# A change to a kernel

A Trainium2 kernel in Tile. Each change is traced through the code before it is run; then its result is given, and at the end why.

## The inputs

The reference program's inputs, by name, type and shape:

~~~text
x: float32 [8, 256, 512]
ctx_2048: float32 [8, 256, 512]
mask_1x1xSxS2_fc1: float32 [1, 1, 256, 256]
mask_Bx1xSxS2_ff1: float32 [8, 1, 256, 256]
L0_xattn_w_q: float32 [512, 512]
L0_xattn_w_k: float32 [512, 512]
L0_xattn_w_v: float32 [512, 512]
L0_xattn_w_o: float32 [512, 512]
L0_xattn_alpha: float32 []
L1_xattn_Wqkv0: float32 [3072, 256]
L1_xattn_Wqkv1: float32 [3072, 256]
L1_xattn_Winj0: float32 [3072, 256]
L1_xattn_Winj1: float32 [3072, 256]
L1_xattn_Wo: float32 [256, 1024]
L1_xattn_bo: float32 [256]
L1_xattn_r_w_bias: float32 [16, 64]
L2_xattn_ln1_s: float32 [512]
L2_xattn_ln1_b: float32 [512]
L2_xattn_w_qkv: float32 [512, 1536]
L2_xattn_b_qkv: float32 [1536]
L2_xattn_w_ao: float32 [512, 512]
L2_xattn_b_ao: float32 [512]
L2_xattn_ln2_s: float32 [512]
L2_xattn_ln2_b: float32 [512]
L2_xattn_w_q: float32 [512, 512]
L2_xattn_b_q: float32 [512]
L2_xattn_w_kv: float32 [512, 1024]
L2_xattn_b_kv: float32 [1024]
L2_xattn_w_co: float32 [512, 512]
L2_xattn_b_co: float32 [512]
L2_xattn_ln3_s: float32 [512]
L2_xattn_ln3_b: float32 [512]
L2_xattn_w1: float32 [512, 2048]
L2_xattn_b1: float32 [2048]
L2_xattn_w2: float32 [2048, 512]
L2_xattn_b2: float32 [512]
L3_xattn_ln1_w: float32 [512]
L3_xattn_ln1_b: float32 [512]
L3_xattn_ln2_w: float32 [512]
L3_xattn_ln2_b: float32 [512]
L3_xattn_maa_x: float32 [512]
L3_xattn_maa_w1: float32 [512, 160]
L3_xattn_maa_w2: float32 [5, 32, 512]
L3_xattn_maa_stack: float32 [1, 5, 512]
L3_xattn_time_decay: float32 [512]
L3_xattn_td_w1: float32 [512, 64]
L3_xattn_td_w2: float32 [64, 512]
L3_xattn_u: float32 [32, 16, 1]
L3_xattn_Wr: float32 [512, 512]
L3_xattn_Wk: float32 [512, 512]
L3_xattn_Wv: float32 [512, 512]
L3_xattn_Wg: float32 [512, 512]
L3_xattn_Wo: float32 [512, 512]
L3_xattn_gn_w: float32 [512]
L3_xattn_gn_b: float32 [512]
L3_xattn_ffn_maa_k: float32 [512]
L3_xattn_ffn_maa_r: float32 [512]
L3_xattn_Wfk: float32 [512, 512]
L3_xattn_Wfr: float32 [512, 512]
L3_xattn_Wfv: float32 [512, 512]
~~~

## The kernel

This version passes the check below. Parts that the changes do not touch are left out, as marked.

~~~python
import math
from contextlib import ExitStack
from itertools import chain
import numpy as _np
import concourse.bass as bass
import concourse.tile as tile
from concourse import mybir
from concourse._compat import with_exitstack
from concourse.masks import make_identity
F32 = mybir.dt.float32
F32R = mybir.dt.float32r
AF = mybir.ActivationFunctionType
# ... lines 13 to 18 left out
H = 512
class K:
# ... lines 21 to 23 left out
    def hi(self, eng, dst, src):
        nc = self.nc
        if eng == "a":
            nc.scalar.copy(dst, src)
# ... lines 28 to 44 left out
def layer0(k, B, ident, xn, xT, cT, wq, wk, wv, woT, alpha, zout):
    tc, nc = k.tc, k.nc
    scale = 1.0 / math.sqrt(H)
    with ExitStack() as ctx:
# ... lines 49 to 54 left out
        with tc.tile_pool(name="l0s", bufs=2, reuse_waits="tile") as sp:
            for (a, b, dh, dl) in ((wk, wq, MTh, MTl), (wv, woT, WVh, WVl)):
                hl = []
                for nm, src in (("a", a), ("b", b)):
# ... lines 59 to 64 left out
                    hl.append((h_, l_))
# ... lines 66 to 132 left out
def layer1(k, B, ident, z, u, w, woT, bo, rwb, zout):
    tc, nc = k.tc, k.nc
    NP = 8
    NU = (B // 2) * NP
    ET = mybir.EngineType
    with ExitStack() as ctx:
# ... lines 139 to 142 left out
        rb = cp.tile([P, NP], F32, name="rb"); nc.sync.dma_start(rb, rwb)
# ... lines 144 to 149 left out
        with tc.tile_pool(name="l1zz", bufs=1, reuse_waits="tile") as zzp:
            zz = zzp.tile([64, 512], F32, name="zz")
            nc.vector.memset(zz, 0.0)
            for i in range(2):
                for bb in range(2):
                    for h in range(2):
                        r = 64 + 2 * bb + h
                        nc.scalar.copy(X2s[i][64:128, bb, h], zz)
# ... lines 158 to 170 left out
        U, A, posts = {}, {}, []
# ... lines 172 to 176 left out
        def acts(bp, q):
            d = A[bp]
            f, c = d["f", q], q % 2
            h_ = zp.tile([P, 2, 512], F32R, tag=f"{q}h", name="zh")
            l_ = zp.tile([P, 2, 512], F32R, tag=f"{q}l", name="zl")
            k.split(h_, l_, f)
            d[q] = h_, l_
            if q == 0:
                d["acc"] = ap_.tile([P, 2, 2, 512], F32, tag="acc", name="acc")
            if q < 2:
                nc.gpsimd.tensor_scalar(d["acc"][:, c], f, 1.0, bot[:, c:c + 1], ALU.mult, ALU.add)
        def weights(un, t, eng="pp"):
            wf = wp.tile([P, 2, 2, 2, P], F32, tag="wf", name="wf")
            nc.sync.dma_start(wf, w[un % NP, :, t])
            wh = wp.tile([P, 2, 2, 2, P], F32R, tag="wh", name="wh", bufs=3)
            wl = wp.tile([P, 2, 2, 2, P], F32R, tag="wl", name="wl", bufs=3)
            for i in range(2):
                k.split(wh[:, i], wl[:, i], wf[:, i], *eng)
            U.setdefault(un, {})["w", t] = wh, wl
        def gemm(un, t, i, part):
            d, a = U[un], A[un // NP]
            hs = slice(i * SH, i * SH + SH)
            if part == 0:
                d["g"] = pg.tile([P, 2, SH], F32, tag="g", name="g")
            ps = d["g"]
            wh, wl = d["w", t]
            for q in (2 * part, 2 * part + 1):
                ah, al = (x[:, :, hs] for x in a[q])
                lh, ll = (x[:, i, q // 2, q % 2] for x in (wh, wl))
                nc.tensor.matmul(ps, lh, ah, start=(q == 0), stop=False)
                nc.tensor.matmul(ps, lh, al, start=False, stop=False)
                nc.tensor.matmul(ps, ll, ah, start=False, stop=(q == 3))
            if part == 0:
                return
            if i == 0:
                if t == 0:
                    d["X1"], d["X2"] = xp.tile([P, 2, 2, 512], F32R, tag="X1", name="X1"), X2s[un % 2]
                elif t == 1:
                    d["K1"], d["K2"] = xp.tile([P, 2, 2, 512], F32R, tag="K1", name="K1"), K2s[un % 2]
                else:
                    d["VT"] = vp.tile([P, 2, 512], F32, tag="VT", name="VT", bufs=1)
            bias = lambda h: rb[h * 64:h * 64 + 64, un % NP:un % NP + 1]
            def act():
                if t == 2:
                    nc.scalar.copy(d["VT"][:, :, hs], ps)
                for h in range(2 if t < 2 else 0):
                    src = ps[h * 64:h * 64 + 64]
                    if t == 0:
                        nc.scalar.activation(d["X1"][0:64, :, h, hs], src, AF.Identity, bias=bias(h))
                    else:
                        nc.scalar.copy(d["K1"][0:64, :, h, hs], src)
            def rest():
                for h in range(2):
                    src = ps[h * 64:h * 64 + 64]
                    if t == 0:
                        nc.vector.scalar_tensor_tensor(d["X1"][64:128, :, h, hs], src, bias(h), d["X1"][0:64, :, h, hs].bitcast(F32), ALU.add, ALU.subtract)
                    else:
                        nc.vector.tensor_tensor(d["K2"][0:64, :, h, hs], src, d["K1"][0:64, :, h, hs].bitcast(F32), ALU.subtract)
                if i == 1:
                    a_, b_ = (d["X2"][0:64], d["X1"][0:64]) if t == 0 else (d["K1"][64:128], d["K1"][0:64])
                    for bb in range(2):
                        k.hi("p", a_[:, bb], b_[:, bb].bitcast(F32))
            posts.append((act, rest if t < 2 else None))
        def turn_v(un, bb):
            d = U[un]
            ps = pg.tile([P, 4, P], F32, tag="g", name="g")
            for j in range(4):
                nc.tensor.transpose(ps[:, j], d["VT"][:, bb, j * P:j * P + P], ident)
            v = d["V", bb] = vp.tile([P, 4, P], F32, tag="V", name="V")
            posts.append((lambda: nc.scalar.copy(v, ps), None))
        def row_max(un, m):
            d = U[un]
            bb, h, it = m // 2 % 2, m % 2, m // 4
            if m == 0:
                d["mc"] = sm.tile([P, 4, 4], F32, name="mc")
            ps = p_s.tile([P, 512], F32, tag="s", name="s")
            nc.tensor.matmul(ps, d["X1"][:, bb, h, it * P:it * P + P], d["K1"][:, bb, h], start=True, stop=True)
            nc.vector.tensor_reduce(d["mc"][:, it, 2 * bb + h:2 * bb + h + 1], ps, AX.X, ALU.max)
        def max_rows(un):
            d = U[un]
# ... lines 257 to 267 stand in the diff
            js = slice(j * P, j * P + P)
            if h == 0:
                d["P", s // 2] = ppl.tile([P, 2, 512], F32, tag="P", name="Pt")
            ps = p_t.tile([P, 512], F32, tag="t", name="t")
            nc.tensor.matmul(ps, d["K1"][:, bb, h, js], d["X1"][:, bb, h], start=True, stop=False)
            nc.tensor.matmul(ps, d["K2"][:, bb, h, js], d["X2"][:, bb, h], start=False, stop=True)
            nc.scalar.activation(d["P", s // 2][:, h], ps, AF.Exp, scale=0.125)
        def pv(un, g):
            d = U[un]
            bb, j = divmod(g, 4)
            if j == 0:
                d["pav"] = p_a.tile([P, 512], F32, tag="av", name="pav")
            pav, Pt = d["pav"], d["P", g]
            for h in range(2):
                nc.tensor.matmul(pav[h * 64:h * 64 + 64], d["V", bb][:, j, h * 64:h * 64 + 64], Pt[:, h], start=(j == 0), stop=(j == 3))
            if j == 1:
                d["Q", bb] = ppl.tile([P, 2, 512], F32, tag="Q", name="Q", bufs=2)
                nc.vector.tensor_tensor(d["Q", bb], d["P", g - 1], Pt, ALU.add)
            elif j > 1:
                nc.vector.tensor_tensor(d["Q", bb], d["Q", bb], Pt, ALU.add)
            if j == 3:
                av = d["av", bb] = ap_.tile([P, 512], F32, tag="av", name="av", bufs=3)
                posts.append((lambda: nc.scalar.copy(av, pav), None))
        def wo_split(un):
            wof = wp.tile([P, SH], F32, tag="wof", name="wof", bufs=1)
            nc.sync.dma_start(wof, woT[:, un % NP])
            wo = U[un]["wo"] = [wp.tile([P, SH], F32R, tag=n, name=n) for n in ("woh", "wol")]
            k.split(*wo, wof, "p", "p")
        def sums(un):
            d = U[un]
            ps = pg.tile([P, 512], F32, tag="g", name="psum")
            for i in range(4):
                nc.tensor.matmul(ps[32 * i:32 * i + 32], ones[:, :32], d["Q", i // 2][:, i % 2], start=True, stop=True, tile_position=(0, 32 * i))
            def spread():
                ss = ap_.tile([P, 512], F32, tag="av", name="ss", bufs=3)
                nc.scalar.copy(ss, ps)
                d1 = dp.tile([4, 512], F32, tag="d1", name="d1")
                for i in range(4):
                    nc.sync.dma_start(d1[i:i + 1], ss[32 * i:32 * i + 1])
                rr = sm.tile([P, 16], F32, tag="rr", name="rr")
                nc.sync.dma_start(rr, d1.rearrange("r (q c) -> (r q) c", c=16))
                d["rr"] = rr
            posts.append((spread, None))
        def sums2(un):
            d = U[un]
            r2 = sm.tile([P, 16], F32, tag="r2", name="r2")
            nc.vector.reciprocal(r2, d["rr"])
            d2 = dp.tile([4, 512], F32, tag="d2", name="d2")
            nc.sync.dma_start(d2.rearrange("r (q c) -> (r q) c", c=16), r2)
            for bb in range(2):
                r_ = d["r", bb] = ap_.tile([P, 512], F32, tag="rb", name="rb_")
                for h in range(2):
                    nc.sync.dma_start(r_[64 * h:64 * h + 64], d2[2 * bb + h:2 * bb + h + 1].broadcast_to((64, 512)))
        def sums_now(un, bb):
            d = U[un]
            ps = p_s.tile([P, 8], F32, tag="s", name="sc")
            for h in range(2):
                for it in range(4):
                    nc.tensor.matmul(ps[:, 4 * h + it:4 * h + it + 1], d["Q", bb][:, h, it * P:it * P + P], ones[:, 0:1], start=True, stop=True)
            r = sm.tile([P, 8], F32, tag="r2", name="r2")
            nc.vector.reciprocal(r, ps)
            D = ppl.tile([P, 2, 512], F32, tag="P", name="D")
            for h in range(2):
                for it in range(4):
                    nc.vector.tensor_scalar(D[:, h, it * P:it * P + P], ident, r[:, 4 * h + it:4 * h + it + 1], None, ALU.mult)
            pr = d["r", bb] = p_t.tile([P, 512], F32, tag="t", name="pr")
            for h in range(2):
                nc.tensor.matmul(pr[64 * h:64 * h + 64], ones[:, :64], D[:, h], start=True, stop=True)
        def heads(un, bb, eng="pp"):
            d = U[un]
            an = d["av", bb]
            nc.vector.tensor_tensor(an, an, d["r", bb], ALU.mult)
            d["a", bb] = [ap_.tile([P, 512], F32R, tag=n, name=n, bufs=1) for n in ("ah", "al")]
            k.split(*d["a", bb], an, *eng)
        def outproj(un, bb, ot):
            d = U[un]
            acc = A[un // NP]["acc"]
            po = pg.tile([P, 512], F32, tag="g", name="po")
            os_ = slice(ot * P, ot * P + P)
            k.mm3(po, [(d["wo"][0][:, os_], d["wo"][1][:, os_], *d["a", bb])])
            posts.append((lambda: nc.vector.tensor_tensor(acc[:, ot, bb], acc[:, ot, bb], po, ALU.add), None))
        def centre(bp, bb):
            d = A[bp]
            acc = d["acc"]
            ps = pg.tile([P, 512], F32, tag="g", name="mu")
            for ot in range(2):
                nc.tensor.matmul(ps, mean, acc[:, ot, bb], start=(ot == 0), stop=(ot == 1))
            s = d["sq", bb] = ppl.tile([P, 2, 512], F32, tag="P", name="sq")
            def post():
                for ot in range(2):
                    x = acc[:, ot, bb]
                    nc.vector.tensor_tensor(x, x, ps, ALU.subtract)
                    nc.scalar.activation(s[:, ot], x, AF.Square)
            posts.append((None, post))
        def variance(bp, bb):
            d = A[bp]
            ps = pg.tile([P, 4], F32, tag="g", name="va")
            for it in range(4):
                for ot in range(2):
                    nc.tensor.matmul(ps[:, it:it + 1], d["sq", bb][:, ot, it * P:it * P + P], mean[:, 0:1], start=(ot == 0), stop=(ot == 1))
            if bb == 0:
                d["va"] = sm.tile([P, 8], F32, tag="va", name="va", bufs=1)
            posts.append((None, lambda: nc.vector.tensor_copy(d["va"][:, 4 * bb:4 * bb + 4], ps)))
        def deviation(bp):
            va = A[bp]["va"]
            nc.scalar.activation(va, va, AF.Sqrt, bias=k.eps)
            nc.vector.reciprocal(va, va)
        def normed(bp, bb):
            d = A[bp]
            D = ppl.tile([P, 2, 4, P], F32, tag="P", name="D")[:, 0]
            for it in range(4):
                nc.vector.tensor_scalar(D[:, it], ident, d["va"][:, 4 * bb + it:4 * bb + it + 1], None, ALU.mult)
            ps = pg.tile([P, 4, P], F32, tag="g", name="rs")
            nc.tensor.matmul(ps, ones, D, start=True, stop=True)
            def post():
                for ot in range(2):
                    x = d["acc"][:, ot, bb]
                    nc.vector.tensor_tensor(x, x, ps.rearrange("p q c -> p (q c)"), ALU.mult)
                nc.scalar.dma_start(zout[2 * bp + bb].rearrange("(t p) l -> p t l", p=P), d["acc"][:, :, bb])
            posts.append((None, post))
        E(tc.manual_schedule(engines={ET.PE, ET.DVE, ET.Pool, ET.Activation}))
        for q in range(4):
            raw(0, q)
            acts(0, q)
        for t in (1, 0, 2):
            weights(0, t, "ap" if t == 2 else "av")
        for un in range(-1, NU + 1):
            cur, nxt, prv = 0 <= un < NU, un + 1 < NU, un >= 1
            end, last = un == NU, un == NU - 1
            bp = (un - 2) // NP
            done = un >= 2 and (un - 2) % NP == NP - 1 and not end
            for s in range(16):
                todo, posts = posts, []
# ... lines 401 to 428 stand in the diff
                        wo_split(un - 1)
                    if s == 6:
                        sums2(un - 1)
                    if s in (9, 12):
# ... lines 433 to 440 stand in the diff
                    if s in (5, 8):
                        variance(bp, s // 8)
                    if s == 10:
                        deviation(bp)
                    if s in (11, 13):
                        normed(bp, s // 13)
                if un + 2 < NU:
                    if s in (4, 8, 14):
                        weights(un + 2, {4: 1, 8: 0, 14: 2}[s])
                    if (un + 2) % NP == 0:
                        b1 = (un + 2) // NP
                        if s in (5, 6):
                            raw(b1, s - 5)
                        if s >= 13:
# ... lines 455 to 462 stand in the diff
                    if s == 10:
                        sums_now(un, 0)
                if end:
                    bp = NU // NP - 1
                    if s == 0:
                        heads(un - 1, 0, "av")
                        outproj(un - 1, 0, 0)
                        outproj(un - 1, 0, 1)
                    if s == 1:
                        sums_now(un - 1, 1)
                        heads(un - 1, 1, "av")
                        centre(bp, 0)
                    if s == 2:
                        outproj(un - 1, 1, 0)
                        outproj(un - 1, 1, 1)
                    if s == 3:
                        variance(bp, 0)
                        centre(bp, 1)
                    if s == 4:
                        variance(bp, 1)
                    if s == 5:
                        deviation(bp)
                        normed(bp, 0)
                        normed(bp, 1)
def ln_rows(k, pool, dst, src, n):
    nc = k.nc
    mv = pool.tile([P, n, 2], F32, tag="mv", name="mv")
    for i in range(n):
        st = pool.tile([P, 6], F32, tag="st", name="st")
        nc.vector.bn_stats(st, src[i])
        nc.vector.bn_aggr(mv[:, i], st)
    sd = pool.tile([P, n], F32, tag="sd", name="sd")
    nc.scalar.activation(sd, mv[:, :, 1], AF.Sqrt, bias=k.eps)
    rd = pool.tile([P, n], F32, tag="rd", name="rd")
    nc.vector.reciprocal(rd, sd)
    for i in range(n):
        nc.vector.tensor_scalar(dst[i], src[i], mv[:, i, 0:1], rd[:, i:i + 1], ALU.subtract, ALU.mult)
def attention(k, B, ident, xin, xout, wq, wk, wv, wo, bq, bk, bv, bo, lns, lnb, mask, kvT):
    tc, nc = k.tc, k.nc
    HD = 32
    scale = 1.0 / math.sqrt(HD)
    self_kv = kvT is None
    NB = B // 2
    with ExitStack() as ctx:
        E = ctx.enter_context
        cp = E(tc.tile_pool(name="atc", bufs=1, reuse_waits="tile"))
        xp = E(tc.tile_pool(name="atx", bufs=2, reuse_waits="tile"))
        qp = E(tc.tile_pool(name="atq", bufs=2, reuse_waits="tile"))
        sp = E(tc.tile_pool(name="atp", bufs=4, reuse_waits="tile"))
        sm = E(tc.tile_pool(name="atm", bufs=4, reuse_waits="tile"))
        pg = E(tc.tile_pool(name="atg", bufs=2, space=PSUM, reuse_waits="tile"))
        p_s = E(tc.tile_pool(name="ats", bufs=2, space=PSUM, reuse_waits="tile"))
        p_a = E(tc.tile_pool(name="ata", bufs=1, space=PSUM, reuse_waits="tile"))
        S, masks = {}, {}
        def load_in(bp):
            d = S[bp] = {}
            xi = d["xi"] = xp.tile([P, 4, H], F32, tag="xi", name="xi", bufs=1)
            for bb in range(2):
                nc.sync.dma_start(xi[:, 2 * bb:2 * bb + 2], xin[2 * bp + bb].rearrange("(t p) e -> p t e", p=P))
        def get_mask(b):
            key = b if mask.shape[0] > 1 else 0
            if key not in masks:
                n = 2 if mask.shape[0] > 1 else 1
                m = xp.tile([P, 2, SH], F32, tag="mk", name="mk", bufs=n)
                nc.sync.dma_start(m, mask[key].rearrange("(t p) j -> p t j", p=P))
                c = xp.tile([P, 2, SH], F32, tag="mc", name="mc", bufs=n)
                nc.gpsimd.tensor_scalar(c, m, 1.0, 10000.0, ALU.subtract, ALU.mult)
                masks[key] = (m, c)
            return masks[key]
        load_in(0)
        def col(nm, a):
            t = cp.tile([P, 4], F32, name=nm)
            nc.sync.dma_start(t, a)
            return t
        s_, b_, q_, k_, v_ = col("lns", lns), col("lnb", lnb), col("bq", bq), col("bk", bk), col("bv", bv)
        sq = cp.tile([P, 4], F32, name="sq")
        nc.vector.tensor_scalar(sq, s_, scale, None, ALU.mult)
        def weight(name, src, sc, bias):
            h_ = cp.tile([P, 4, H], F32R, name=name + "h")
            l_ = cp.tile([P, 4, H], F32R, name=name + "l")
# ... lines 543 to 545 left out
            for c0 in (0, 2):
                f = sp.tile([P, 2, H], F32, tag="T", name="wst")
                nc.sync.dma_start(f, s3[:, c0:c0 + 2])
                f2.append(f)
# ... lines 550 to 619 left out
        def value(bp, tk):
# ... lines 621 to 625 left out
            return lambda: nc.scalar.copy(V, ps), None
# ... lines 627 to 674 left out
        def flip(u, h2):
# ... lines 676 to 681 left out
            nc.scalar.copy(PT, Tp)
# ... lines 683 to 698 left out
        posts = []
        for n in range(-10, NS + 13):
            todo = []
            for f, _ in posts:
# ... lines 703 to 712 left out
            for _, f in posts:
                if f:
                    f()
            for bp in range(NB):
# ... lines 717 to 735 left out
                if not self_kv and -8 <= r < -4:
                    todo.append(load_kv(bp, r + 8))
                if r in (-6, -5):
                    todo += [turn(bp, 2 * (r + 6)), turn(bp, 2 * (r + 6) + 1)]
                if -4 <= r < 12 and r % 4 < 2:
                    todo.append(qk(bp, r // 4 + 1, "qk"[r % 4]))
                if r in (-2, -1, 2, 3):
                    todo.append(value(bp, {-2: 0, -1: 1, 2: 2, 3: 3}[r]))
                o = (20, 21, 22, 23) if last else (22, 23, 26, 27)
                if r + 2 in o:
                    todo.append(load_xr(bp, o.index(r + 2)))
                if r in o:
                    todo.append(outproj(bp, o.index(r)))
# ... lines 749 to 752 left out
            posts = todo
        for _, f in posts:
            f()
def mlp(k, B, ident, xin, xout, w1, b1, w2, b2, lns, lnb):
    tc, nc = k.tc, k.nc
    NB = B // 2
    with ExitStack() as ctx:
# ... lines 760 to 762 left out
        xp = E(tc.tile_pool(name="mlx", bufs=1, reuse_waits="tile"))
# ... lines 764 to 769 left out
        def load(dst, src):
# ... lines 771 to 775 left out
            q_.append(getattr(ins, "ins", ins))
# ... lines 777 to 797 left out
        load(b1t, b1)
# ... lines 799 to 817 left out
        for bp in range(NB):
# ... lines 819 to 827 left out
            for f in range(16):
# ... lines 829 to 837 left out
                prev.append((f, hh, hl))
# ... lines 839 to 867 left out
def layer3a(k, B, ident, xin, gout, oout, st0, s0, w):
    tc, nc = k.tc, k.nc
    with ExitStack() as ctx:
# ... lines 871 to 877 left out
        xp = E(tc.tile_pool(name="tmx", bufs=2, reuse_waits="tile"))
# ... lines 879 to 906 left out
        pm = const("pm", w["c_pm"])
        S, later = {}, []
        def mix(b, j):
# ... lines 910 to 912 left out
            for c2 in range(2):
# ... lines 914 to 918 left out
                out.append(ps)
# ... lines 920 to 936 left out
        def keep(b, nm, n, j, c2):
            if c2 == 0:
                S[b][nm] = ap_.tile([P, 4, SH], F32, tag=nm, name=nm)
            nc.scalar.copy(S[b][nm][:, 2 * c2:2 * c2 + 2], project(b, n, j, c2))
        def proj(b, r):
# ... lines 942 to 958 left out
            elif r == -3:
# ... lines 960 to 967 left out
                for q, (o0, n) in enumerate(((0, 128), (128, 32))):
# ... lines 969 to 973 left out
                    d["xt"].append(t)
# ... lines 975 to 986 left out
            elif r == 1:
# ... lines 988 to 990 left out
                later.append((d["vv"].rearrange("(c p) t -> p c t", p=P), d["v"]))
# ... lines 992 to 1021 left out
            if r in (6, 7):
# ... lines 1023 to 1025 left out
                if r == 7:
                    later.append((gout[b].rearrange("(c p) t -> p c t", p=P), d["g"]))
        def load_A(b, c):
            A = S[b]["A", c] = bp_.tile([P, 16, SH], F32, tag="A", name="A", bufs=3)
# ... lines 1030 to 1032 left out
        def kv(b, c, q):
            A = S[b]["A", c][:, 8 * q:8 * q + 8]
            pmul(k, A, A, S[b]["k"][:, c].unsqueeze(1).broadcast_to((P, 8, SH)))
        def bonus(b, c):
            d = S[b]
            rw = d["rw", c] = p_r.tile([P, 2, SH], F32, tag="rw", name="rw")
            nc.scalar.copy(rw[:, 0], d["r"][:, c])
            nc.scalar.copy(rw[:, 1], d["w"][:, c])
# ... lines 1041 to 1045 left out
        def scan(b, c, q):
            d = S[b]
            A = d["A", c][:, 8 * q:8 * q + 8]
# ... lines 1049 to 1055 left out
        def reduce(b, c, q):
# ... lines 1057 to 1065 left out
            if q == 1:
                for g in range(4):
                    nc.tensor.matmul(po[32 * g:32 * g + 32], pm[:, g], cv, start=False, stop=True, tile_position=(0, 32 * g))
                oT = d["oT", c] = xp.tile([P, SH], F32, tag="oT", name="oT")
                nc.scalar.copy(oT, po)
        def store(b, c):
# ... lines 1072 to 1077 left out
            for it in range(2):
                nc.scalar.copy(on[:, it, c * P:c * P + P].rearrange("p (h m g) -> p h m g", h=8, m=4), pt[:, it].rearrange("p (g m h) -> p h m g", h=8, m=4))
            if c == 3:
                later.append((oout[b].rearrange("(t p) e -> p t e", p=P), on))
# ... lines 1082 to 1103 left out
def layer3b(k, B, ident, xin, gin, oin, xout, st0, w):
    tc, nc = k.tc, k.nc
    NB = B // 2
    with ExitStack() as ctx:
# ... lines 1108 to 1240 left out
        def weave(*gens):
            n = max(g[1] for g in gens)
            for i in range(n):
                for g, m in gens:
                    for _ in range((i + 1) * m // n - i * m // n):
                        next(g, None)
        weave((front(0), 8), (chain(*[weight(n) for n in ("Wfk", "Wfr", "Wfv")]), 9))
        for bp in range(NB):
            for _ in mixes(bp):
# ... lines 1250 to 1253 left out
def tile_kernel(ctx, tc, *aps):
# ... lines 1255 to 1275 left out
    mlp(k, B, ident, xs[3], xs[4], a["w1"], a["b1"], a["w2"], a["b2"], a["ln3_s"], a["ln3_b"])
    layer3a(k, B, ident, xs[4], gs, os_, a["st1"], a["s0"], a)
    layer3b(k, B, ident, xs[4], gs, os_, a["out"], a["st0"], a)
def _layouts(i):
# ... lines 1280 to 1290 left out
    d = {
# ... lines 1292 to 1295 left out
        "b1": cols(l2("b1")), "b2": row(l2("b2")), "b_ao": row(l2("b_ao")), "b_co": row(l2("b_co")),
# ... lines 1297 to 1319 left out
def kernel(**inputs):
# ... lines 1321 to 1327 left out
    for name, v in _layouts(inputs).items():
        v = _np.ascontiguousarray(v)
        arrays[f"in_{name}_dram"] = v
        _ORDER.append(name)
        args.append(nc.dram_tensor(f"in_{name}_dram", v.shape, _mybir.dt.from_np(v.dtype), kind="ExternalInput").ap())
    _ORDER.append("out")
    args.append(nc.dram_tensor("out_0_dram", (8, SH, H), F32, kind="ExternalOutput").ap())
# ... lines 1335 to 1338 left out
~~~

## The check

Each version is built for the chip and then run in the instruction-level simulator with its race detector on. The run must end, and the outputs must be finite and agree with the reference within bounds. A version can fail by a data race, a semaphore race, a deadlock, NaN or inf, wrong values, a read of memory that it has not written, or a refusal by the build. The simulator fills memory that was never written with NaN and refuses most reads of bytes that still belong to an earlier tile. Tile gives a tile its slot at its first write; tiles of one tag take their slots in the order in which the code first writes them, while other ready work may be reordered; a deadlock over slots is found when the kernel is built. The race detector takes semaphore waits and drains, with what follows from them, as order. Queue order serves between TensorE's matmuls and transposes, except in the row-tile case below; on another engine it does not order a compute instruction's write after an earlier compute instruction's read, whatever the distance. It also counts as data races, when nothing orders them, two engines on one PSUM bank and 32-partition quadrant, reads included; two matmuls from different row tiles of one tiling mode into one bank and quadrant; and two Pool instructions in which different Q7 cores both read or both write the same 16 partitions, the cores being counted from each operand's start partition. A wait on an engine's compute instruction covers its earlier compute instructions. Most reads of SBUF or PSUM bytes last written under another tensor's name are refused, padding included.

## Change 1, to the kernel above

~~~diff
--- before.py
+++ after.py
@@ -257,11 +257,9 @@
             pm = p_s.tile([4, 512], F32, tag="s", name="pm")
             for it in range(4):
                 nc.tensor.transpose(pm[:, it * P:it * P + P], d["mc"][:, it], ident)
-            def put():
-                for bb in range(2):
-                    for h in range(2):
-                        nc.scalar.copy(d["X2"][64:68, bb, h], pm)
-            posts.append((put, None))
+            for bb in range(2):
+                for h in range(2):
+                    nc.scalar.copy(d["X2"][64:68, bb, h], pm)
         def probs(un, s):
             d = U[un]
             bb, j, h = s // 8, s // 2 % 4, s % 2
@@ -401,28 +399,35 @@
                 for f, _ in todo:
                     if f:
                         f()
-                g = {0: (1, 0, 0), 1: (1, 0, 1), 2: (1, 1, 0), 3: (1, 1, 1), 4: (0, 0, 0), 5: (0, 0, 1), 6: (0, 1, 0), 7: (0, 1, 1),
+                if s < 7:
+                    for _, f in todo:
+                        if f:
+                            f()
+                if cur and s == 0:
+                    max_rows(un)
+                if nxt and s == 0:
+                    gemm(un + 1, 1, 0, 0)
+                    gemm(un + 1, 1, 0, 1)
+                if cur:
+                    if s in (0, 5):
+                        turn_v(un, s // 5)
+                    probs(un, s)
+                n = (1, 2, 1, 2, 2, 1, 2, 2, 1, 2)
+                if nxt and s >= 6:
+                    for m in range(sum(n[:s - 6]), sum(n[:s - 5])):
+                        row_max(un + 1, m)
+                g = {2: (1, 1, 0), 3: (1, 1, 1), 4: (0, 0, 0), 5: (0, 0, 1), 6: (0, 1, 0), 7: (0, 1, 1),
                      9: (2, 0, 0), 10: (2, 0, 1), 12: (2, 1, 0), 13: (2, 1, 1)}.get(s) if nxt else None
-                if g and s == 0:
+                if g:
                     gemm(un + 1, *g)
-                if cur:
-                    probs(un, s)
-                    if s == 2:
-                        turn_v(un, 1)
-                if nxt and 7 <= s < 15:
-                    row_max(un + 1, 2 * (s - 7))
-                    row_max(un + 1, 2 * (s - 7) + 1)
-                if g and s:
-                    gemm(un + 1, *g)
-                if nxt and s == 15:
-                    turn_v(un + 1, 0)
                 if prv and s == 0:
                     pv(un - 1, 7)
                 if cur and s >= 2 and s % 2 == 0:
                     pv(un, s // 2 - 1)
-                for _, f in todo:
-                    if f:
-                        f()
+                if s >= 7:
+                    for _, f in todo:
+                        if f:
+                            f()
                 if prv and not end:
                     if s == 1:
                         sums(un - 1)
@@ -433,8 +438,6 @@
                         heads(un - 1, s // 12)
                     if s in (11, 12, 14, 15):
                         outproj(un - 1, s // 14, s % 2 if s > 12 else s - 11)
-                if nxt and s == 15:
-                    max_rows(un + 1)
                 if done:
                     if s in (3, 6):
                         centre(bp, s // 6)
@@ -455,8 +458,8 @@
                             acts(b1, s - 13)
                         if s in (13, 14):
                             raw(b1, s - 11)
-                if nxt and s == 0 and un >= 0 and (un + 1) % NP == 0:
-                    acts((un + 1) // NP, 3)
+                        if s == 15:
+                            acts(b1, 3)
                 if last:
                     if s == 9:
                         wo_split(un)
~~~

### Trace

1. Hunks in order.
   - `max_rows`: the four copies of `pm` (tag "s") into `d["X2"][64:68]` are issued at once instead of through `posts`.
   - Step loop: second-half posts run early for s < 7. `max_rows(un)` and both parts of `gemm(un+1,1,0,·)` run at s=0. `turn_v` moves to s=0 and s=5 (tags "g", "V"). `row_max` runs over s=6..15 (tags "s", "mc") and comes before `gemm`.
   - The s=15 `max_rows(un + 1)` is removed.
   - `acts(b1, 3)` moves from s=0 of the next unit to s=15 (tags "3h", "3l").

2. Row maxima count. `n = (1, 2, 1, 2, 2, 1, 2, 2, 1, 2)` sums to 16. s=6 gives m=0, s=7 gives 1 and 2, s=8 gives 3, s=10 ends at m=7, s=11 gives m=8, and s=15 gives 14 and 15. All 16 columns of `mc` are written, each once.

3. Is `X1`/`K1` complete when m=0 reads it at s=6? `gemm(un+1,0,0,1)` is at s=5. Its `act` runs at the top of s=6 and writes `X1[0:64]`. Its `rest` now also runs there and writes `X1[64:128]`, since 6 < 7. `row_max` stands after both. For K1, i=0 is issued at s=0 and posted at s=1; i=1 is issued at s=2 and 3 and posted at s=4, where `k.hi("p", ...)` fills `K1[64:128]`. The columns with `it` >= 2 need i=1 of t=0: gemm at s=6 and 7, posts at s=8, first reader m=8 at s=11. Every source is written before its reader in the code, so the dependencies are true RAW edges.

4. The `mc` and `pm` path. The last reduces are at s=15 of un-1, and the transposes are at s=0 of un. The four ScalarE copies follow, then `probs(un, 0)` reads `d["X2"]`. X2 rows 0:64 were copied at s=8 of un-1. `X2s[un % 2]` was last read by unit un-2 at its s=15. For un=-1, `cur` is false, and unit 0 gets its maxima during un=-1 and its `max_rows` at un=0. No unit is skipped: the last, NU-1, has `cur` true at s=0. The next `mc` is first written at s=6, after this one was transposed, so even a single slot would serve.

5. Do the immediate copies block ScalarE in a cycle? They wait for TensorE transposes, which wait for the s=15 reduces on VectorE. Those reduces wait only for `row_max` matmuls of s=15. No instruction in that chain waits for a ScalarE instruction at or after the copies. The chain costs time only.

6. Gemm parts 0 and 1 at s=0 need q=0..3 of `A[(un+1)//NP]`. At un=6, `acts(1,0..2)` come at s=13, 14, 15 and now `acts(1,3)` at s=15, after `raw(b1, 3)` at s=14. At un=7, s=0 the part-1 loop finds `a[3]`. The old q=3 tiles are last read by gemm (2,1,1) at s=13 of un=6, so their slots free without a later instruction. Unit 0 has all four from the prologue.

7. V path. VT of un is completed by the post at s=14 of un-1. Transposes at s=0 and s=5 read it, and the next VT write is at s=11. V(un,0) is copied at s=1 and first read by `pv(un, 0)` at s=2. V(un,1) is copied at s=6 and first read by g=4 at s=10. V(un-1,1) is last read by `pv(un - 1, 7)` at s=0. Two slots suffice; the printed lines do not show the pool's count, but the demand is no higher than before.

8. Tag "g", whose count is left out; suppose two. At s=0 the gemm tile and the `turn_v` tile are live; the earlier `po` is read at the top of s=0. At s=1 both are read before `sums`. s=2 and 3 hold a gemm tile, with `centre` at s=3; both are read at s=4.

9. At s=5 with `done`, three tiles meet: gemm (0,0), `turn_v(un,1)` and `variance(bp, 0)`. Is this a cycle? The variance matmuls come last on TensorE in that step and wait for a slot. The readers that free one are the V copy, and the gemm `act` together with `rest`, at the top of s=6. Both inputs are already complete on TensorE before the variance. ScalarE ahead of them has only exps of s ≤ 5, whose matmuls also precede it. VectorE's `rest` needs only that `act`. So the third tile waits and then proceeds. At s=6 gemm (0,1) and `centre` wait on posts of the same step that stand before them. No cycle.

10. Tag "P". The post of `centre(bp, 0)` at s=4 now writes `sq` before the exp of s=4. P0 and P1 are still held until `pv(un, 1)` at s=4. With three slots, `sq` takes the third and exp(4) waits for `pv(un, 1)` and the Q addition. On TensorE, `pv(un, 1)` follows probs(4) matmuls and `gemm(0,0,0)`, neither of which needs exp(4); gemm's slot is freed by posts placed before. VectorE's addition needs P0, P1 and a Q slot, last read at s=1. With two slots the same chain frees both. This too resolves.

11. Weights. `weights(un+2,1)` at s=4 follows the last t=1 gemm at s=3; t=0 at s=8 follows s=7; t=2 at s=14 follows s=13. Three "wh" slots hold. K1(un+1) and K2s[(un+1)%2] are written from s=1, after unit un-1's last probs at its s=15.

12. PSUM sharing and Pool. The PSUM tiles of the moved accesses are each in their own bank, and their reader/writer pairs have true dependencies. GEMM readers on ScalarE and VectorE touch the same `ps`; the Trainium skill's PSUM page says two engines on one bank and quadrant collide even when both read, and the Tile page says that Tile serializes same-bank pairs of two engines within a tensor. For t=0 and t=1, VectorE also takes ScalarE's output as operand. Pool's `k.hi` still precedes the s=4 weight split, so its neighbours keep their order. Operands, shapes and partitions of the moved instructions are unchanged.

13. The last unit has `nxt` false: no gemm or `row_max`, but `turn_v(un, ·)` still runs at s=0 and 5, and `sums_now(un, 0)` at s=10 finds Q done at s=8.

14. Weighing: no read lacks its earlier write, and the two places of raised slot demand (steps 9 and 10) drain through instructions that do not depend on the waiter. The riskiest new access is m=0 at s=6, closed by the `if s < 7` loop that issues `rest` ahead of it. The residual risk is in hidden pool sizes. The version is forecast to pass.

Verdict before the run: it passes the check (chance of passing: 87 in 100).

### Result

The version passed the check.

## Why change 1 passed

A near version read memory that it had not written, or went out of bounds:

~~~text
RuntimeError: Attempt to read data for sbuf tensor X1_1611 (id: 188) accessed memory that's potentially conflicting with
  - tTh_1164 (line 89, id: 127)
~~~

From that version to this one:

~~~diff
--- before.py
+++ after.py
@@ -400,5 +400,5 @@
                     if f:
                         f()
-                if s < 6:
+                if s < 7:
                     for _, f in todo:
                         if f:
@@ -425,5 +425,5 @@
                 if cur and s >= 2 and s % 2 == 0:
                     pv(un, s // 2 - 1)
-                if s >= 6:
+                if s >= 7:
                     for _, f in todo:
                         if f:
~~~

The tightest place is the first `row_max` of the next unit. `gemm(un + 1, 0, 0, 1)` at s=5 queues `act` and `rest`, both run at s=6, and `row_max` m=0 is also at s=6. Its matmul reads `d["X1"][:, bb, h, it * P:it * P + P]`, all 128 partitions. `act` fills `[0:64]` at the top of the step; `rest` fills `[64:128]`. With `if s < 7` that `rest` stands ahead of `row_max`, so both halves are written under this name before the read.

In the near version, `if s < 6` and `if s >= 6` left `rest` at s=6 behind `row_max` and `pv`. The matmul then stood in the code ahead of the first write of `X1[64:128]`, so no earlier write under that name could serve it. The message names `X1_1611` over bytes of `tTh_1164`. It does not name the instruction; m=0 at s=6 is the likely reader. The rule comes from the stated check: most reads of bytes last written under another tensor's name are refused.

The kernel before the change started `row_max` at s=7, one step after that `rest`, so its late posts were harmless. For the i=1 half, `rest` is late at s=8, but its first reader is m=8 at s=11.

On a chip. No chip run of this version is shown, and a pass in the simulator leaves that open.

The trace in hindsight. Step 3 decided it. Step 9's "ScalarE ahead of them has only exps" is false: the post of `centre(bp, 0)` at s=4 puts two `AF.Square` activations there, besides the `X2` copies at s=0 and the gemm and V copies. None needs the variance tile, so its end stands. Step 5's "wait only for `row_max` matmuls" leaves out the in-order VectorE queue, such as the `pv` addition at s=14, which needs an exp ahead of the copies; no cycle follows. The m counts (16 in all, m=8 at s=11) recount correctly. Steps 7, 8 and 10 rested on left-out pool sizes, step 8 on a supposed two; the pass settles that the real sizes give no deadlock in the build.

To carry over. When a reader is moved a step earlier in a pipeline with deferred posts, find the post that writes each partition half it reads, and check whether that post runs before or after it within the same step.
